# A change to a kernel

A Trainium2 kernel in raw Bass for eight cores. Each change is traced through the code before it is run; then its result is given, and at the end why.

## The kernel

This version passes the check below. Parts that the changes do not touch are left out, as marked.

~~~python
import numpy as np
from contextlib import ExitStack
import concourse.bass as bass
import concourse.mybir as mybir
from concourse.bass_utils import run_bass_kernel_spmd
F32 = mybir.dt.float32
BF16 = mybir.dt.bfloat16
AF = mybir.ActivationFunctionType
ALU = mybir.AluOpType
D = 1024
NCH = 8
H = 16
W = 128
WPS = 32
STW = 4
EPS = 1e-5
NEG = -1.0e30
NP = 3
NT = 4
NM = 8
NR = 5
def build_program(n_windows=64):
    assert n_windows % STW == 0
    NW = n_windows
    NST = NW // STW
    TOK = NW * W
    nc = bass.Bass("TRN2", target_bir_lowering=False)
    x_h = nc.dram_tensor("x", [TOK, D], F32, kind="ExternalInput").ap()
    xt_h = nc.dram_tensor("xt", [NST, 128, NCH, STW * W], F32, kind="ExternalInput").ap()
    wq_h = nc.dram_tensor("Wq", [D, D], F32, kind="ExternalInput").ap()
    wk_h = nc.dram_tensor("Wk", [D, D], F32, kind="ExternalInput").ap()
    wv_h = nc.dram_tensor("Wv", [D, D], F32, kind="ExternalInput").ap()
    wo_h = nc.dram_tensor("Wo", [D, D], F32, kind="ExternalInput").ap()
    wft_h = nc.dram_tensor("WfT", [D, D], F32, kind="ExternalInput").ap()
    bq_h = nc.dram_tensor("bq", [128, NCH], F32, kind="ExternalInput").ap()
    bk_h = nc.dram_tensor("bk", [128, NCH], F32, kind="ExternalInput").ap()
    bv_h = nc.dram_tensor("bv", [128, NCH], F32, kind="ExternalInput").ap()
    bo_h = nc.dram_tensor("bo", [D], F32, kind="ExternalInput").ap()
    bf_h = nc.dram_tensor("bf", [D], F32, kind="ExternalInput").ap()
    vrt_h = nc.dram_tensor("VrT", [32, D], F32, kind="ExternalInput").ap()
    ct_h = nc.dram_tensor("CT", [32, D], F32, kind="ExternalInput").ap()
    out_h = nc.dram_tensor("out", [TOK, D], F32, kind="ExternalOutput").ap()
    ctx = ExitStack()
    def S(*a):
        return ctx.enter_context(nc.sbuf_tensor(*a))
    def P(*a):
        return ctx.enter_context(nc.psum_tensor(*a))
    def sem(name):
        return ctx.enter_context(nc.semaphore(name))
# ... lines 50 to 53 left out
    wt = S("wt", [128, NCH, D], BF16)
# ... lines 55 to 61 left out
    xT = S("xT", [128, 2, NCH, STW * W], BF16)
    qT = S("qT", [128, 2, NCH, STW * W], BF16)
    kT = S("kT", [128, NCH, 2 * STW * W], BF16)
    v_sb = S("v_sb", [128, 2 * STW, D], BF16)
    ms = S("ms", [128, NM, 2 * W], F32)
    pr = S("pr", [128, NP, D], BF16)
    pT = S("pT", [128, NT, NCH, W], BF16)
    ao = S("ao", [128, D], BF16)
    aoT = S("aoT", [128, NCH, W], BF16)
    bo_bc = S("bo_bc", [128, D], F32)
    x2b = S("x2b", [128, D], BF16)
    x2T = S("x2T", [128, NCH, W], BF16)
    res = S("res", [128, NR, D], F32)
    mneg = S("mneg", [128, 2, H], F32)
    sums = S("sums", [128, 2, H], F32)
    rec = S("rec", [128, 2, H], F32)
    bst = S("bst", [128, 2, 2, 2, 6], F32)
    mv = S("mv", [128, 2, 2, 2], F32)
    negm = S("negm", [128, 2, 2, 1], F32)
    lnv = S("lnv", [128, 2, 2, 1], F32)
    rstd = S("rstd", [128, 2, 2, 1], F32)
    nmr = S("nmr", [128, 2, 2, 1], F32)
    raw = [w[:].rearrange("p c f -> p (c f)").bitcast(F32)[:, i * D:(i + 1) * D]
           for w in (wt, wo) for i in range(4)]
    ct = xT[0:32, 0, 4:6, :].rearrange("p c f -> p (c f)")
    vrt = xT[0:32, 0, 6:8, :].rearrange("p c f -> p (c f)")
    bvx = x2T
    wf_st = [v_sb[:, i:i + 2, :].rearrange("p a f -> p (a f)").bitcast(F32) for i in (4, 6)]
    wf_st += [res[:, 3, :], res[:, 4, :]]
    dn = [P(f"dn{i}", [128, 512], F32) for i in range(4)]
    sh = [P(f"sh{i}", [128, 512], F32) for i in range(4)]
    all8 = dn + sh
    s_const = sem("s_const")
    s_zero = sem("s_zero")
    s_bias = sem("s_bias")
    s_raw = [sem(f"s_raw{i}") for i in range(8)]
    s_ca = sem("s_ca")
    s_cd = sem("s_cd")
    s_cp = sem("s_cp")
    s_p = sem("s_p")
    s_pa = sem("s_pa")
    s_pd = sem("s_pd")
    s_cv = sem("s_cv")
    s_bf = sem("s_bf")
    s_bo = sem("s_bo")
# ... lines 107 to 109 left out
    s_dense = sem("s_dense")
# ... lines 111 to 122 left out
    s_x2b = sem("s_x2b")
    s_x2t = sem("s_x2t")
    s_x2 = sem("s_x2")
    s_y1p = sem("s_y1p")
    s_y2p = sem("s_y2p")
    s_out = sem("s_out")
    s_res = [sem(f"s_res{i}") for i in range(NR)]
    s_st = [sem(f"s_st{i}") for i in range(NR)]
    def first(w):
        return w % WPS == 0
    chunks = []
# ... lines 134 to 137 left out
    place = {c: i for i, c in enumerate(chunks)}
    def home(i):
        return i % 8 if i < 28 else i % 4
    def landed(i):
        return 16 * (i // 8 + 1 if i < 28 else 4 + (i - 28) // 4 + 1)
    def cast_from(i):
        kind, c = chunks[i]
        if kind in "xy":
            return xt_h["xy".index(kind), :, 2 * c:2 * c + 2, :].rearrange("p c f -> p (c f)")
        return {"q": wq_h, "k": wk_h, "v": wv_h, "o": wo_h}[kind][c * 128:(c + 1) * 128, :]
    def cast_to(i):
        kind, c = chunks[i]
        if kind in "xy":
            return xT[:, "xy".index(kind), 2 * c:2 * c + 2, :].rearrange("p c f -> p (c f)")
        return {"q": wq, "k": wk, "v": wv, "o": wo}[kind][:, c, :]
    def wait_cast(e, i):
        if i >= 28:
            e.wait_ge(s_cp, i - 27)
        else:
            e.wait_ge(s_cd if i % 2 == 0 else s_ca, i // 2 + 1)
    def quad_banks(j):
        return sh[0:2] if j in (0, 3) else sh[2:4]
    number, evicted_by, nth = {}, {}, {}
    by_number = []
    def count(g, engine):
        number[g] = len(by_number)
        by_number.append(g)
        evicted_by[g] = engine
        nth[g] = 1 + sum(1 for o in by_number[:-1] if evicted_by[o] is engine)
    def qkv_group(st, i):
        if i < 16:
            return ("QK"[i % 2], st, i // 2)
        return ("V", st, (i - 16) // 2, (i - 16) % 2)
    def qkv_groups(s, a, b):
        st = s // STW + 1
        if st >= NST:
            return []
        return [qkv_group(st, 6 * (s % STW) + i) for i in range(a, b)]
    def fold_chunks(s, place):
        return {(1, 3): [0], (1, 4): [1], (1, 5): [2], (1, 6): [3],
                (2, 1): [4], (2, 2): [5], (2, 3): [6], (2, 4): [7]}.get((s, place), [])
    def wo_first(s):
        return s >= NW - STW
    def count_qkv(g):
        count(g, "DVE" if g[0] == "K" or (g[0] == "V" and g[3] == 1) else "ACT")
    def count_fold(s, place):
        for c in fold_chunks(s, place):
            count(("E", c, 0), "DVE")
            count(("E", c, 1), "DVE")
    for s in range(NW + 2):
        for g in qkv_groups(s, 0, 2):
# ... lines 189 to 193 left out
        for g in qkv_groups(s, 3, 4):
            count_qkv(g)
        count_fold(s, 3)
        for g in qkv_groups(s, 4, 6):
            count_qkv(g)
        count_fold(s, 4)
        if s >= 2 and not wo_first(s):
            count(("WF", s - 2, 0), "DVE")
            count(("WF", s - 2, 1), "DVE")
        count_fold(s, 5)
        if s == 1:
            count(("B", 0), "DVE")
            count(("B", 1), "DVE")
        if 1 <= s <= NW:
            count(("WO", s - 1, 0), "DVE")
            count(("WO", s - 1, 1), "DVE")
        if s >= 2 and wo_first(s):
            count(("WF", s - 2, 0), "DVE")
            count(("WF", s - 2, 1), "DVE")
        count_fold(s, 6)
    with ctx:
        block = ctx.enter_context(nc.Block())
        @block.sync
        def _(e):
            def load_chunk(i):
                if i >= 5:
                    e.wait_ge(s_raw[home(i - 5)], landed(i - 5))
                if i >= 28:
                    wait_cast(e, i - 4)
                elif i >= 8:
                    wait_cast(e, i - 8)
                e.dma_start(out=raw[home(i)], in_=cast_from(i)).then_inc(s_raw[home(i)], 16)
            for i in range(36):
                load_chunk(i)
                if i == 9:
                    for src, dst in [(bq_h, bqc), (bk_h, bkc), (bv_h, bvc)]:
                        e.dma_start(out=dst[:], in_=src[:, :]).then_inc(s_bias, 16)
            e.dma_start(out=res[:, 0, :], in_=x_h[0:W, :]).then_inc(s_res[0], 16)
            e.dma_start(out=bo_bc[:], in_=bo_h.rearrange("(o f) -> o f", o=1).broadcast_to([128, D])
                        ).then_inc(s_bo, 16)
            def load_wf(c):
                if c >= 4:
                    e.wait_ge(s_dd, nth["E", c - 4, 1])
                e.dma_start(out=wf_st[c % 4], in_=wft_h[c * 128:(c + 1) * 128, :]).then_inc(s_wf[c % 4], 16)
            def transpose_p(n):
                e.wait_ge(s_e, 4 * (n + 1))
                if n >= NT:
                    e.wait_ge(s_av, (n - NT) // 2 + 1)
                e.dma_start_transpose(pT[:, n % NT], pr[:, n % NP, :]).then_inc(s_pt[n % NT], 16)
            def transpose_x2(w):
                e.wait_ge(s_x2b, w + 1)
                if w >= 1:
                    e.wait_ge(s_dense, number["WF", w - 1, 1] + 1)
                e.dma_start_transpose(x2T[:], x2b[:]).then_inc(s_x2t, 16)
            for s in range(NW + 3):
                if s >= 3:
                    w = s - 3
                    e.wait_ge(s_out, w + 1)
                    e.dma_start(out=out_h[w * W:(w + 1) * W, :], in_=res[:, w % NR, :]
                                ).then_inc(s_st[w % NR], 16)
                if 2 <= s <= NW + 1 and not wo_first(s - 1):
                    transpose_x2(s - 2)
                if s == 2:
                    load_wf(6)
                    load_wf(7)
                if s < NW:
                    transpose_p(4 * s)
                if s == 0:
                    load_chunk(36)
                    load_chunk(37)
                if 1 <= s <= NW:
                    w = s - 1
                    e.wait_ge(s_ao, 2 * w + 2)
                    if w >= 1:
                        e.wait_ge(s_dense, number["WO", w - 1, 1] + 1)
                    e.dma_start_transpose(aoT[:], ao[:]).then_inc(s_aot, 16)
                if s < NW:
                    transpose_p(4 * s + 1)
                if s == 0:
                    load_chunk(38)
                    load_chunk(39)
                if s + 1 < NW:
                    w = s + 1
                    if w >= NR:
                        e.wait_ge(s_st[w % NR], 16 * (w // NR))
                    elif w >= 3:
                        e.wait_ge(s_dd, nth["E", w + 3, 1])
                    e.dma_start(out=res[:, w % NR, :], in_=x_h[w * W:(w + 1) * W, :]
                                ).then_inc(s_res[w % NR], 16)
                if s < NW:
                    transpose_p(4 * s + 2)
                if s == 1:
                    load_wf(4)
                if s < NW:
                    transpose_p(4 * s + 3)
                if s == 0:
                    for c in range(4):
                        load_wf(c)
                if s == 1:
                    load_wf(5)
                if 1 <= s <= NW and wo_first(s):
                    transpose_x2(s - 1)
            for i in range(NR):
                e.wait_ge(s_st[i], 16 * ((NW - 1 - i) // NR + 1))
        @block.tensor
        def _(e):
            def free_bank(g):
                n = number[g]
                if n >= 4:
                    o = by_number[n - 4]
                    e.wait_ge(s_da if evicted_by[o] == "ACT" else s_dd, nth[o])
                return dn[n % 4]
            def project_q(st, co):
                bank = free_bank(("Q", st, co))
                for ci in range(NCH):
                    t = e.matmul(bank[:], wq[:, ci, co * 128:(co + 1) * 128], xT[:, st % 2, ci, :],
                                 start=(ci == 0), stop=(ci == NCH - 1))
                t.then_inc(s_dense, 1)
            def project_k(st, co):
                bank = free_bank(("K", st, co))
                for ci in range(NCH):
                    t = e.matmul(bank[:], wk[:, ci, co * 128:(co + 1) * 128], xT[:, st % 2, ci, :],
                                 start=(ci == 0), stop=(ci == NCH - 1))
                t.then_inc(s_dense, 1)
            def project_v(st, tc, half):
                bank = free_bank(("V", st, tc, half))
                for ci in range(NCH):
                    t = e.matmul(bank[:], xT[:, st % 2, ci, tc * W:(tc + 1) * W],
                                 wv[:, ci, half * 512:(half + 1) * 512],
                                 start=(ci == 0), stop=(ci == NCH - 1))
                t.then_inc(s_dense, 1)
            def project(s, a, b):
                for g in qkv_groups(s, a, b):
                    if s % STW == 0 and a == 0 and g[0] == "Q":
                        if g[1] == 1:
                            wait_cast(e, place["y", 3])
                        else:
                            e.wait_ge(s_xt[g[1] % 2], 64 * ((g[1] - 2) // 2 + 1))
                    if g[0] == "Q":
                        project_q(g[1], g[2])
                    elif g[0] == "K":
                        project_k(g[1], g[2])
                    else:
                        project_v(g[1], g[2], g[3])
            def fold(s, place):
                for c in fold_chunks(s, place):
                    if c == 0:
                        e.wait_ge(s_cv, 32)
                    for half in range(2):
                        bank = free_bank(("E", c, half))
                        e.matmul(bank[:], vrt[:, c * 128:(c + 1) * 128],
                                 ct[:, half * 512:(half + 1) * 512], start=True, stop=True
                                 ).then_inc(s_dense, 1)
            def scores(w, j):
                sc = quad_banks(j)
                if w % STW == 0 and w > 0 and j == 0:
                    e.wait_ge(s_da, nth["Q", w // STW, NCH - 1])
                    e.wait_ge(s_dd, nth["K", w // STW, NCH - 1])
                if w == 0 and j == 0:
                    e.wait_ge(s_pa, 12)
                    e.wait_ge(s_pd, 12)
                if j == 0 and w > 0:
                    e.wait_ge(s_t, H * w)
                elif j == 2:
                    e.wait_ge(s_t, H * w + 8)
                elif j == 3 and w > 0:
                    e.wait_ge(s_ao, 2 * w)
                elif j == 3:
                    e.wait_ge(s_t, 4)
                for hp in range(2):
                    co = 2 * j + hp
                    at = 256 * hp
                    cur = (w % 8) * W
                    for r in range(2):
                        rows = slice(64 * r, 64 * r + 64)
                        q_sl = qT[rows, (w // STW) % 2, co, (w % STW) * W:(w % STW + 1) * W]
                        if first(w):
                            e.matmul(sc[r][:, at + W:at + 2 * W], q_sl, kT[rows, co, cur:cur + W],
                                     start=True, stop=True).then_inc(s_s, 1)
                        elif w % 8 == 0:
                            e.matmul(sc[r][:, at:at + W], q_sl, kT[rows, co, 7 * W:8 * W],
                                     start=True, stop=True)
                            e.matmul(sc[r][:, at + W:at + 2 * W], q_sl, kT[rows, co, cur:cur + W],
                                     start=True, stop=True).then_inc(s_s, 1)
                        else:
                            e.matmul(sc[r][:, at:at + 2 * W], q_sl, kT[rows, co, cur - W:cur + W],
                                     start=True, stop=True).then_inc(s_s, 1)
            def attend(w):
                e.wait_ge(s_t, H * (w + 1) + 4 if w + 1 < NW else H * NW)
                if w % STW == 0 and w > 0:
                    e.wait_ge(s_da, nth["V", w // STW, 3, 0])
                    e.wait_ge(s_dd, nth["V", w // STW, 3, 1])
                for b in range(2):
                    for j in range(2 * b, 2 * b + 2):
# ... lines 388 to 400 left out
            def ffn(w):
                if w == 0:
                    e.wait_ge(s_dd, nth["E", 7, 1])
                e.wait_ge(s_x2t, 16 * (w + 1))
                for half in range(2):
                    bank = free_bank(("WF", w, half))
                    for ci in range(NCH):
                        t = e.matmul(bank[:], x2T[:, ci, :], wt[:, ci, half * 512:(half + 1) * 512],
                                     start=(ci == 0), stop=(ci == NCH - 1))
                    t.then_inc(s_dense, 1)
            def out_proj(w):
                e.wait_ge(s_aot, 16 * (w + 1))
                for half in range(2):
                    bank = free_bank(("WO", w, half))
                    for ci in range(NCH):
                        t = e.matmul(bank[:], aoT[:, ci, :], wo[:, ci, half * 512:(half + 1) * 512],
                                     start=(ci == 0), stop=(ci == NCH - 1))
                    t.then_inc(s_dense, 1)
            for m in range(3):
                for ci in range(NCH):
                    if m == 0 and ci % 2 == 0:
                        wait_cast(e, place["x", ci // 2])
                    wait_cast(e, place["qkv"[m], ci])
                    for b in range(8):
                        if m > 0 and ci == 0:
                            e.wait_ge(s_pa if b % 2 == 0 else s_pd, 4 * (m - 1) + b // 2 + 1)
                        if m < 2:
                            t = e.matmul(all8[b][:], (wq, wk)[m][:, ci, b * 128:(b + 1) * 128],
# ... lines 429 to 434 left out
                        if ci == NCH - 1:
                            t.then_inc(s_p, 1)
            for s in range(NW + 2):
                if s < NW:
# ... lines 439 to 447 left out
                fold(s, 3)
                if s < NW:
                    scores(s, 2)
                    scores(s, 3)
                project(s, 4, 6)
                fold(s, 4)
                if s >= 2 and not wo_first(s):
                    ffn(s - 2)
                fold(s, 5)
                if s == 1:
                    e.wait_ge(s_bvx, 1)
                    wait_cast(e, place["o", 7])
                    for half in range(2):
                        bank = free_bank(("B", half))
                        for ci in range(NCH):
                            t = e.matmul(bank[:], bvx[:, ci, :], wo[:, ci, half * 512:(half + 1) * 512],
                                         start=(ci == 0), stop=(ci == NCH - 1))
                        t.then_inc(s_dense, 1)
                if 1 <= s <= NW:
                    out_proj(s - 1)
                if s >= 2 and wo_first(s):
                    ffn(s - 2)
                fold(s, 6)
        @block.scalar
        def _(e):
            def evict_q(st, co):
                g = ("Q", st, co)
                e.wait_ge(s_dense, number[g] + 1)
                e.activation(qT[:, st % 2, co, :], dn[number[g] % 4][:], AF.Identity,
                             bias=bqc[:, co:co + 1], scale=1.0).then_inc(s_da, 1)
            def evict_v(st, tc):
                g = ("V", st, tc, 0)
                e.wait_ge(s_dense, number[g] + 1)
                e.copy(v_sb[:, (st * STW + tc) % 8, 0:512], dn[number[g] % 4][:]).then_inc(s_da, 1)
            def evict_first(m):
                for b in range(0, 8, 2):
                    e.wait_ge(s_p, 8 * m + b + 1)
                    if m == 0:
                        if b == 0:
                            e.wait_ge(s_bias, 48)
                        e.activation(qT[:, 0, b, :], all8[b][:], AF.Identity, bias=bqc[:, b:b + 1],
                                     scale=1.0).then_inc(s_pa, 1)
                    elif m == 1:
                        e.activation(kT[:, b, 0:STW * W], all8[b][:], AF.Identity,
                                     bias=bkc[:, b:b + 1], scale=1.0).then_inc(s_pa, 1)
                    else:
                        e.copy(v_sb[:, b // 2, 0:512], all8[b][:]).then_inc(s_pa, 1)
            def evict(s, a, b):
                for g in qkv_groups(s, a, b):
                    if g[0] == "Q":
                        evict_q(g[1], g[2])
                    elif g[0] == "V" and g[3] == 0:
                        evict_v(g[1], g[2])
            def exps(w, j):
                n = 4 * w + j
                lo = W if first(w) else 0
                if n >= NP:
                    m = n - NP
                    e.wait_ge(s_pt[m % NT], 16 * (m // NT + 1))
                if j == 0 and w >= 2:
                    e.wait_ge(s_rec, w - 1)
                for hh in range(4):
                    h = 4 * j + hh
                    i = H * w + h
                    e.wait_ge(s_t, i + 1)
                    e.activation(pr[:, n % NP, 256 * hh + lo:256 * hh + 256], ms[:, i % NM, lo:2 * W],
                                 AF.Exp, bias=mneg[:, w % 2, h:h + 1], scale=-1.0,
                                 accum_out=sums[:, w % 2, h:h + 1]).then_inc(s_e, 1)
            def norm_factors(k, w, s_read, read):
                p = w % 2
                if w >= 2:
                    e.wait_ge(s_read, read)
                e.wait_ge(s_bn[k], 4 * w + 3)
                e.activation(lnv[:, k, p, :], mv[:, k, p, 1:2], AF.Ln, bias=eps_c[:], scale=1.0
                             ).then_inc(s_rs[k], 1)
                e.wait_ge(s_rs[k], 3 * w + 1)
                e.activation(rstd[:, k, p, :], lnv[:, k, p, :], AF.Exp, scale=-0.5).then_inc(s_rs[k], 1)
                e.wait_ge(s_rs[k], 3 * w + 2)
                e.wait_ge(s_bn[k], 4 * w + 4)
                e.activation(nmr[:, k, p, :], negm[:, k, p, :], AF.Identity, scale=rstd[:, k, p, :]
                             ).then_inc(s_rs[k], 1)
            def first_norm(w):
                norm_factors(0, w, s_x2, w - 1)
                if w >= 1:
                    e.wait_ge(s_x2t, 16 * w)
                e.wait_ge(s_rs[0], 3 * w + 3)
                e.activation(x2b[:], res[:, w % NR, :], AF.Identity, bias=nmr[:, 0, w % 2, :],
                             scale=rstd[:, 0, w % 2, :]).then_inc(s_x2b, 1)
            for i in range(1, 28, 2):
                e.wait_ge(s_raw[home(i)], landed(i))
                e.copy(cast_to(i), raw[home(i)]).then_inc(s_ca, 1)
                if chunks[i] == ("k", 1):
                    evict_first(0)
                if chunks[i] == ("v", 1):
                    evict_first(1)
            evict_first(2)
            e.wait_ge(s_const, 2)
            e.wait_ge(s_zero, 1)
            for s in range(NW + 2):
                if 2 <= s <= NW + 1 and not wo_first(s - 1):
                    first_norm(s - 2)
                if s < NW:
                    exps(s, 0)
                evict(s, 0, 2)
                if s < NW:
                    exps(s, 1)
                evict(s, 2, 4)
                if s < NW:
                    exps(s, 2)
                evict(s, 4, 6)
                if s < NW:
                    exps(s, 3)
                if 1 <= s <= NW and wo_first(s):
                    first_norm(s - 1)
                if s >= 2:
                    norm_factors(1, s - 2, s_out, s - 3)
        @block.vector
        def _(e):
            def evict_k(st, co):
                g = ("K", st, co)
                at = (st % 2) * STW * W
                e.wait_ge(s_dense, number[g] + 1)
                e.tensor_scalar(out=kT[:, co, at:at + STW * W], in0=dn[number[g] % 4][:],
                                scalar1=bkc[:, co:co + 1], scalar2=None, op0=ALU.add
                                ).then_inc(s_dd, 1)
            def evict_v(st, tc):
                g = ("V", st, tc, 1)
                e.wait_ge(s_dense, number[g] + 1)
                e.tensor_copy(out=v_sb[:, (st * STW + tc) % 8, 512:1024], in_=dn[number[g] % 4][:]
                              ).then_inc(s_dd, 1)
            def evict(s, a, b):
                for g in qkv_groups(s, a, b):
                    if g[0] == "K":
                        evict_k(g[1], g[2])
                    elif g[0] == "V" and g[3] == 1:
                        evict_v(g[1], g[2])
            def evict_first(m):
                for b in range(1, 8, 2):
                    e.wait_ge(s_p, 8 * m + b + 1)
                    if m == 0:
                        if b == 1:
                            e.wait_ge(s_bias, 48)
                        e.tensor_scalar(out=qT[:, 0, b, :], in0=all8[b][:], scalar1=bqc[:, b:b + 1],
                                        scalar2=None, op0=ALU.add).then_inc(s_pd, 1)
                    elif m == 1:
                        e.tensor_scalar(out=kT[:, b, 0:STW * W], in0=all8[b][:],
                                        scalar1=bkc[:, b:b + 1], scalar2=None, op0=ALU.add
                                        ).then_inc(s_pd, 1)
                    else:
                        e.tensor_copy(out=v_sb[:, b // 2, 512:1024], in_=all8[b][:]).then_inc(s_pd, 1)
            def fold(s, place):
                for c in fold_chunks(s, place):
                    if c == 0:
                        e.wait_ge(s_cp, 12)
                    e.wait_ge(s_wf[c % 4], 16 * (c // 4 + 1))
                    for half in range(2):
                        g = ("E", c, half)
                        hs = slice(half * 512, (half + 1) * 512)
                        e.wait_ge(s_dense, number[g] + 1)
                        e.tensor_tensor(out=wt[:, c, hs], in0=dn[number[g] % 4][:],
                                        in1=wf_st[c % 4][:, hs], op=ALU.add).then_inc(s_dd, 1)
            def mask_max(w, j):
                n = 4 * w + j
                lo = W if first(w) else 0
                e.wait_ge(s_s, 4 * n + 4)
                for hh in range(4):
                    h = 4 * j + hh
                    i = H * w + h
                    if i >= NM:
                        e.wait_ge(s_e, i - NM + 1)
                    at = 256 * (hh // 2)
                    e.tensor_tensor_reduce(
                        out=ms[:, i % NM, lo:2 * W], in0=quad_banks(j)[hh % 2][:, at + lo:at + 2 * W],
                        in1=mask[:, lo:2 * W], scale=-0.125, scalar=3.0e38, op0=ALU.add, op1=ALU.min,
                        accum_out=mneg[:, w % 2, h:h + 1]).then_inc(s_t, 1)
            def normalise(w):
# ... lines 624 to 628 left out
                for b in range(2):
                    e.wait_ge(s_av, 2 * w + b + 1)
                    e.tensor_tensor(
# ... lines 632 to 634 left out
                        op=ALU.mult).then_inc(s_ao, 1)
            def add_and_stats(k, w, kind, s_pre):
                p = w % 2
                y = res[:, w % NR, :]
                e.wait_ge(s_pre, w + 1)
                for half in range(2):
                    g = (kind, w, half)
                    hs = slice(half * 512, (half + 1) * 512)
                    e.wait_ge(s_dense, number[g] + 1)
                    e.scalar_tensor_tensor(out=y[:, hs], in0=dn[number[g] % 4][:], scalar=1.0,
                                           in1=y[:, hs], op0=ALU.mult, op1=ALU.add).then_inc(s_dd, 1)
                for half in range(2):
                    e.wait_ge(s_dd, nth[kind, w, half])
                    e.bn_stats(bst[:, k, p, half, :], y[:, half * 512:(half + 1) * 512]
                               ).then_inc(s_bn[k], 1)
                e.wait_ge(s_bn[k], 4 * w + 2)
                if w >= 2:
                    e.wait_ge(s_rs[k], 3 * (w - 2) + 3)
                e.bn_aggr(mv[:, k, p, :], bst[:, k, p, :, :]).then_inc(s_bn[k], 1)
                e.wait_ge(s_bn[k], 4 * w + 3)
                e.tensor_scalar(out=negm[:, k, p, :], in0=mv[:, k, p, 0:1], scalar1=-1.0, scalar2=None,
                                op0=ALU.mult).then_inc(s_bn[k], 1)
            for i in range(0, 28, 2):
                e.wait_ge(s_raw[home(i)], landed(i))
                e.tensor_copy(out=cast_to(i), in_=raw[home(i)]).then_inc(s_cd, 1)
                if chunks[i] == ("q", 6):
                    e.memset(pr[:], 0.0).then_inc(s_zero, 1)
                    e.wait_ge(s_bias, 48)
                    e.tensor_copy(out=bvx[:], in_=bvc[:].unsqueeze(2).broadcast_to([128, NCH, W])
                                  ).then_inc(s_bvx, 1)
                if chunks[i] == ("k", 0):
                    evict_first(0)
                if chunks[i] == ("v", 0):
                    evict_first(1)
            evict_first(2)
            e.wait_ge(s_const, 3)
            for s in range(NW + 2):
                if s < NW:
                    mask_max(s, 0)
                    mask_max(s, 1)
                evict(s, 0, 2)
# ... lines 676 to 680 left out
                fold(s, 3)
                if s < NW:
                    mask_max(s, 2)
                    mask_max(s, 3)
                evict(s, 4, 6)
                fold(s, 4)
                if s >= 2 and not wo_first(s):
                    add_and_stats(1, s - 2, "WF", s_y2p)
                fold(s, 5)
                if s == 1:
                    e.wait_ge(s_bo, 16)
                    for half in range(2):
                        g = ("B", half)
                        hs = slice(half * 512, (half + 1) * 512)
                        e.wait_ge(s_dense, number[g] + 1)
                        e.tensor_tensor(out=bcomb_bc[:, hs], in0=dn[number[g] % 4][:],
                                        in1=bo_bc[:, hs], op=ALU.add).then_inc(s_dd, 1)
                if 1 <= s <= NW:
                    add_and_stats(0, s - 1, "WO", s_y1p)
                if s >= 2 and wo_first(s):
                    add_and_stats(1, s - 2, "WF", s_y2p)
                fold(s, 6)
        @block.gpsimd
        def _(e):
            e.memset(mask[:], 0.0).then_inc(s_const, 1)
            e.memset(eps_c[:], EPS).then_inc(s_const, 1)
            e.wait_ge(s_const, 2)
            e.affine_select(out=mask[:, W:2 * W], in_=mask[:, W:2 * W], compare_op=ALU.is_ge, fill=NEG,
                            base=0, pattern=[[-1, 128]], channel_multiplier=1).then_inc(s_const, 1)
            for i in range(28, 40):
                if chunks[i] == ("o", 0):
                    wait_cast(e, place["v", 2])
                    wait_cast(e, place["v", 3])
                e.wait_ge(s_raw[home(i)], landed(i))
                e.tensor_copy(out=cast_to(i), in_=raw[home(i)]).then_inc(s_cp, 1)
            e.wait_ge(s_p, 24)
            e.dma_start(out=ct, in_=ct_h[:, :]).then_inc(s_cv, 16)
            e.dma_start(out=vrt, in_=vrt_h[:, :]).then_inc(s_cv, 16)
            e.dma_start(out=bffn_bc[:], in_=bf_h.rearrange("(o f) -> o f", o=1).broadcast_to([128, D])
                        ).then_inc(s_bf, 16)
            def load_x(st, i):
                e.dma_start(out=xT[:, st % 2, 2 * i:2 * i + 2, :], in_=xt_h[st, :, 2 * i:2 * i + 2, :]
                            ).then_inc(s_xt[st % 2], 16)
            def second_input(w):
                y = res[:, w % NR, :]
                e.wait_ge(s_x2b, w + 1)
                e.tensor_scalar(out=y, in0=y, scalar1=rstd[:, 0, w % 2, :], scalar2=nmr[:, 0, w % 2, :],
                                op0=ALU.mult, op1=ALU.add).then_inc(s_x2, 1)
                e.wait_ge(s_x2, w + 1)
                e.tensor_tensor(out=y, in0=y, in1=bffn_bc[:], op=ALU.add).then_inc(s_y2p, 1)
            for s in range(NW + 2):
                st = s // STW + 2
                if st < NST:
                    if s % STW == 0 and s > 0:
                        e.wait_ge(s_dense, number["V", st - 2, 3, 1] + 1)
                    if s == 3:
                        e.wait_ge(s_dense, number["E", 7, 1] + 1)
                        load_x(st, 2)
                    if s != 2:
                        load_x(st, s % STW)
                if s == 2:
                    e.wait_ge(s_bf, 16)
                if 2 <= s <= NW + 1 and not wo_first(s - 1):
                    second_input(s - 2)
                if s < NW:
                    y = res[:, s % NR, :]
                    if s == 1:
                        e.wait_ge(s_dd, nth["B", 1])
                        e.wait_ge(s_res[0], 16)
                        e.tensor_tensor(out=res[:, 0, :], in0=res[:, 0, :], in1=bcomb_bc[:], op=ALU.add
                                        ).then_inc(s_y1p, 1)
                    if s >= 1:
                        e.wait_ge(s_res[s % NR], 16 * (s // NR + 1))
                        e.tensor_tensor(out=y, in0=y, in1=bcomb_bc[:], op=ALU.add).then_inc(s_y1p, 1)
                if 1 <= s <= NW and wo_first(s):
                    second_input(s - 1)
                if 2 <= s <= NW + 1:
                    w = s - 2
                    y = res[:, w % NR, :]
                    e.wait_ge(s_rs[1], 3 * w + 3)
                    e.tensor_scalar(out=y, in0=y, scalar1=rstd[:, 1, w % 2, :], scalar2=nmr[:, 1, w % 2, :],
                                    op0=ALU.mult, op1=ALU.add).then_inc(s_out, 1)
    mybir.codegen_inst_isa_subclasses(nc)
    return nc
def kernel(L0_attn_x, L0_attn_Wq, L0_attn_bq, L0_attn_Wk, L0_attn_bk,
           L0_attn_Wv, L0_attn_bv, L0_attn_Wo, L0_attn_bo,
           L0_ffn_W, L0_ffn_b, L0_ffn_V_r, L0_ffn_C):
    x = np.ascontiguousarray(np.asarray(L0_attn_x, dtype=np.float32))
    B, SL, DM = x.shape
# ... lines 770 to 773 left out
    def columns(b):
        return np.ascontiguousarray(np.asarray(b, np.float32).reshape(NCH, 128).T)
# ... lines 776 to 796 left out
    res = run_bass_kernel_spmd(nc, in_maps, core_ids=list(range(n_cores)))
# ... lines 798 to 801 left out
~~~

## The check

Each version is built for the chip and then run in the instruction-level simulator with its race detector on. The run must end, and the outputs must be finite and agree with the reference within bounds. A version can fail by a data race, a semaphore race, a deadlock, NaN or inf, wrong values, a read of memory that it has not written, or a refusal by the build. The simulator fills memory that was never written with NaN and refuses most reads of bytes that still belong to an earlier tile. The race detector takes semaphore waits and drains, with what follows from them, as order. Queue order serves between TensorE's matmuls and transposes, except in the row-tile case below; on another engine it does not order a compute instruction's write after an earlier compute instruction's read, whatever the distance. It also counts as data races, when nothing orders them, two engines on one PSUM bank and 32-partition quadrant, reads included; two matmuls from different row tiles of one tiling mode into one bank and quadrant; and two Pool instructions in which different Q7 cores both read or both write the same 16 partitions, the cores being counted from each operand's start partition. A wait on an engine's compute instruction covers its earlier compute instructions. Most reads of SBUF or PSUM bytes last written under another tensor's name are refused, padding included.

## Change 1, to the kernel above

~~~diff
--- before.py
+++ after.py
@@ -69,6 +69,7 @@
     ao = S("ao", [128, D], BF16)
     aoT = S("aoT", [128, NCH, W], BF16)
     bo_bc = S("bo_bc", [128, D], F32)
+    vrt = S("vrt", [32, D], BF16)
     x2b = S("x2b", [128, D], BF16)
     x2T = S("x2T", [128, NCH, W], BF16)
     res = S("res", [128, NR, D], F32)
@@ -83,9 +84,9 @@
     nmr = S("nmr", [128, 2, 2, 1], F32)
     raw = [w[:].rearrange("p c f -> p (c f)").bitcast(F32)[:, i * D:(i + 1) * D]
            for w in (wt, wo) for i in range(4)]
-    ct = xT[0:32, 0, 4:6, :].rearrange("p c f -> p (c f)")
-    vrt = xT[0:32, 0, 6:8, :].rearrange("p c f -> p (c f)")
+    ct = x2b[0:32, :]
     bvx = x2T
+    x2T_tail = xT[:, 0, 0:2, :].rearrange("p c f -> p (c f)").rearrange("p (c f) -> p c f", f=W)
     wf_st = [v_sb[:, i:i + 2, :].rearrange("p a f -> p (a f)").bitcast(F32) for i in (4, 6)]
     wf_st += [res[:, 3, :], res[:, 4, :]]
     dn = [P(f"dn{i}", [128, 512], F32) for i in range(4)]
@@ -151,10 +152,12 @@
             return xT[:, "xy".index(kind), 2 * c:2 * c + 2, :].rearrange("p c f -> p (c f)")
         return {"q": wq, "k": wk, "v": wv, "o": wo}[kind][:, c, :]
     def wait_cast(e, i):
-        if i >= 28:
-            e.wait_ge(s_cp, i - 27)
+        if i >= 32:
+            e.wait_ge(s_cp, i - 31)
         else:
             e.wait_ge(s_cd if i % 2 == 0 else s_ca, i // 2 + 1)
+    def x2T_of(w):
+        return x2T_tail if w >= TAIL - 2 and w % 2 == 1 else x2T
     def quad_banks(j):
         return sh[0:2] if j in (0, 3) else sh[2:4]
     number, evicted_by, nth = {}, {}, {}
@@ -174,10 +177,15 @@
             return []
         return [qkv_group(st, 6 * (s % STW) + i) for i in range(a, b)]
     def fold_chunks(s, place):
-        return {(1, 3): [0], (1, 4): [1], (1, 5): [2], (1, 6): [3],
-                (2, 1): [4], (2, 2): [5], (2, 3): [6], (2, 4): [7]}.get((s, place), [])
-    def wo_first(s):
-        return s >= NW - STW
+        return {(1, 5): [0], (1, 6): [1], (2, 1): [2, 3], (2, 2): [4], (2, 3): [5, 6],
+                (2, 4): [7]}.get((s, place), [])
+    TAIL = NW - STW
+    def ffn_of(s):
+        if s < TAIL:
+            return [s - 2] if s >= 2 else []
+        if s == TAIL:
+            return []
+        return [s - 3] if s <= NW else [s - 3, s - 2]
     def count_qkv(g):
         count(g, "DVE" if g[0] == "K" or (g[0] == "V" and g[3] == 1) else "ACT")
     def count_fold(s, place):
@@ -197,9 +205,9 @@
         for g in qkv_groups(s, 4, 6):
             count_qkv(g)
         count_fold(s, 4)
-        if s >= 2 and not wo_first(s):
-            count(("WF", s - 2, 0), "DVE")
-            count(("WF", s - 2, 1), "DVE")
+        for w in ffn_of(s):
+            count(("WF", w, 0), "DVE")
+            count(("WF", w, 1), "DVE")
         count_fold(s, 5)
         if s == 1:
             count(("B", 0), "DVE")
@@ -207,30 +215,24 @@
         if 1 <= s <= NW:
             count(("WO", s - 1, 0), "DVE")
             count(("WO", s - 1, 1), "DVE")
-        if s >= 2 and wo_first(s):
-            count(("WF", s - 2, 0), "DVE")
-            count(("WF", s - 2, 1), "DVE")
         count_fold(s, 6)
     with ctx:
         block = ctx.enter_context(nc.Block())
         @block.sync
         def _(e):
             def load_chunk(i):
-                if i >= 5:
-                    e.wait_ge(s_raw[home(i - 5)], landed(i - 5))
+                if i >= 3:
+                    e.wait_ge(s_raw[home(i - 3)], landed(i - 3))
                 if i >= 28:
                     wait_cast(e, i - 4)
                 elif i >= 8:
                     wait_cast(e, i - 8)
                 e.dma_start(out=raw[home(i)], in_=cast_from(i)).then_inc(s_raw[home(i)], 16)
-            for i in range(36):
+            for i in range(34):
                 load_chunk(i)
                 if i == 9:
                     for src, dst in [(bq_h, bqc), (bk_h, bkc), (bv_h, bvc)]:
                         e.dma_start(out=dst[:], in_=src[:, :]).then_inc(s_bias, 16)
-            e.dma_start(out=res[:, 0, :], in_=x_h[0:W, :]).then_inc(s_res[0], 16)
-            e.dma_start(out=bo_bc[:], in_=bo_h.rearrange("(o f) -> o f", o=1).broadcast_to([128, D])
-                        ).then_inc(s_bo, 16)
             def load_wf(c):
                 if c >= 4:
                     e.wait_ge(s_dd, nth["E", c - 4, 1])
@@ -242,25 +244,29 @@
                 e.dma_start_transpose(pT[:, n % NT], pr[:, n % NP, :]).then_inc(s_pt[n % NT], 16)
             def transpose_x2(w):
                 e.wait_ge(s_x2b, w + 1)
-                if w >= 1:
+                if w >= TAIL - 1:
+                    e.wait_ge(s_dense, number["WF", w - 2, 1] + 1)
+                elif w >= 1:
                     e.wait_ge(s_dense, number["WF", w - 1, 1] + 1)
-                e.dma_start_transpose(x2T[:], x2b[:]).then_inc(s_x2t, 16)
+                e.dma_start_transpose(x2T_of(w)[:, :, :], x2b[:]).then_inc(s_x2t, 16)
             for s in range(NW + 3):
-                if s >= 3:
-                    w = s - 3
+                for w in ffn_of(s - 1):
                     e.wait_ge(s_out, w + 1)
                     e.dma_start(out=out_h[w * W:(w + 1) * W, :], in_=res[:, w % NR, :]
                                 ).then_inc(s_st[w % NR], 16)
-                if 2 <= s <= NW + 1 and not wo_first(s - 1):
+                if 2 <= s <= NW + 1:
                     transpose_x2(s - 2)
+                if s == 2:
+                    load_wf(5)
+                if s < NW:
+                    transpose_p(4 * s)
                 if s == 2:
                     load_wf(6)
                     load_wf(7)
-                if s < NW:
-                    transpose_p(4 * s)
                 if s == 0:
+                    load_chunk(34)
+                    load_chunk(35)
                     load_chunk(36)
-                    load_chunk(37)
                 if 1 <= s <= NW:
                     w = s - 1
                     e.wait_ge(s_ao, 2 * w + 2)
@@ -270,8 +276,12 @@
                 if s < NW:
                     transpose_p(4 * s + 1)
                 if s == 0:
+                    load_chunk(37)
                     load_chunk(38)
                     load_chunk(39)
+                    e.dma_start(out=res[:, 0, :], in_=x_h[0:W, :]).then_inc(s_res[0], 16)
+                    e.dma_start(out=bo_bc[:], in_=bo_h.rearrange("(o f) -> o f", o=1).broadcast_to(
+                        [128, D])).then_inc(s_bo, 16)
                 if s + 1 < NW:
                     w = s + 1
                     if w >= NR:
@@ -282,17 +292,15 @@
                                 ).then_inc(s_res[w % NR], 16)
                 if s < NW:
                     transpose_p(4 * s + 2)
-                if s == 1:
-                    load_wf(4)
                 if s < NW:
                     transpose_p(4 * s + 3)
                 if s == 0:
-                    for c in range(4):
-                        load_wf(c)
+                    load_wf(0)
+                    load_wf(1)
                 if s == 1:
-                    load_wf(5)
-                if 1 <= s <= NW and wo_first(s):
-                    transpose_x2(s - 1)
+                    load_wf(2)
+                    load_wf(3)
+                    load_wf(4)
             for i in range(NR):
                 e.wait_ge(s_st[i], 16 * ((NW - 1 - i) // NR + 1))
         @block.tensor
@@ -326,6 +334,7 @@
                 for g in qkv_groups(s, a, b):
                     if s % STW == 0 and a == 0 and g[0] == "Q":
                         if g[1] == 1:
+                            wait_cast(e, place["y", 2])
                             wait_cast(e, place["y", 3])
                         else:
                             e.wait_ge(s_xt[g[1] % 2], 64 * ((g[1] - 2) // 2 + 1))
@@ -405,7 +414,7 @@
                 for half in range(2):
                     bank = free_bank(("WF", w, half))
                     for ci in range(NCH):
-                        t = e.matmul(bank[:], x2T[:, ci, :], wt[:, ci, half * 512:(half + 1) * 512],
+                        t = e.matmul(bank[:], x2T_of(w)[:, ci, :], wt[:, ci, half * 512:(half + 1) * 512],
                                      start=(ci == 0), stop=(ci == NCH - 1))
                     t.then_inc(s_dense, 1)
             def out_proj(w):
@@ -451,8 +460,8 @@
                     scores(s, 3)
                 project(s, 4, 6)
                 fold(s, 4)
-                if s >= 2 and not wo_first(s):
-                    ffn(s - 2)
+                for w in ffn_of(s):
+                    ffn(w)
                 fold(s, 5)
                 if s == 1:
                     e.wait_ge(s_bvx, 1)
@@ -465,8 +474,6 @@
                         t.then_inc(s_dense, 1)
                 if 1 <= s <= NW:
                     out_proj(s - 1)
-                if s >= 2 and wo_first(s):
-                    ffn(s - 2)
                 fold(s, 6)
         @block.scalar
         def _(e):
@@ -533,18 +540,19 @@
                 e.wait_ge(s_rs[0], 3 * w + 3)
                 e.activation(x2b[:], res[:, w % NR, :], AF.Identity, bias=nmr[:, 0, w % 2, :],
                              scale=rstd[:, 0, w % 2, :]).then_inc(s_x2b, 1)
-            for i in range(1, 28, 2):
+            for i in range(1, 32, 2):
+                if i == 29:
+                    evict_first(2)
                 e.wait_ge(s_raw[home(i)], landed(i))
                 e.copy(cast_to(i), raw[home(i)]).then_inc(s_ca, 1)
                 if chunks[i] == ("k", 1):
                     evict_first(0)
                 if chunks[i] == ("v", 1):
                     evict_first(1)
-            evict_first(2)
             e.wait_ge(s_const, 2)
             e.wait_ge(s_zero, 1)
             for s in range(NW + 2):
-                if 2 <= s <= NW + 1 and not wo_first(s - 1):
+                if 2 <= s <= NW + 1:
                     first_norm(s - 2)
                 if s < NW:
                     exps(s, 0)
@@ -557,10 +565,8 @@
                 evict(s, 4, 6)
                 if s < NW:
                     exps(s, 3)
-                if 1 <= s <= NW and wo_first(s):
-                    first_norm(s - 1)
-                if s >= 2:
-                    norm_factors(1, s - 2, s_out, s - 3)
+                for w in ffn_of(s):
+                    norm_factors(1, w, s_out, w - 1)
         @block.vector
         def _(e):
             def evict_k(st, co):
@@ -598,7 +604,7 @@
             def fold(s, place):
                 for c in fold_chunks(s, place):
                     if c == 0:
-                        e.wait_ge(s_cp, 12)
+                        e.wait_ge(s_cp, 8)
                     e.wait_ge(s_wf[c % 4], 16 * (c // 4 + 1))
                     for half in range(2):
                         g = ("E", c, half)
@@ -654,7 +660,9 @@
                 e.wait_ge(s_bn[k], 4 * w + 3)
                 e.tensor_scalar(out=negm[:, k, p, :], in0=mv[:, k, p, 0:1], scalar1=-1.0, scalar2=None,
                                 op0=ALU.mult).then_inc(s_bn[k], 1)
-            for i in range(0, 28, 2):
+            for i in range(0, 32, 2):
+                if i == 28:
+                    evict_first(2)
                 e.wait_ge(s_raw[home(i)], landed(i))
                 e.tensor_copy(out=cast_to(i), in_=raw[home(i)]).then_inc(s_cd, 1)
                 if chunks[i] == ("q", 6):
@@ -666,7 +674,6 @@
                     evict_first(0)
                 if chunks[i] == ("v", 0):
                     evict_first(1)
-            evict_first(2)
             e.wait_ge(s_const, 3)
             for s in range(NW + 2):
                 if s < NW:
@@ -684,8 +691,8 @@
                     mask_max(s, 3)
                 evict(s, 4, 6)
                 fold(s, 4)
-                if s >= 2 and not wo_first(s):
-                    add_and_stats(1, s - 2, "WF", s_y2p)
+                for w in ffn_of(s):
+                    add_and_stats(1, w, "WF", s_y2p)
                 fold(s, 5)
                 if s == 1:
                     e.wait_ge(s_bo, 16)
@@ -697,8 +704,6 @@
                                         in1=bo_bc[:, hs], op=ALU.add).then_inc(s_dd, 1)
                 if 1 <= s <= NW:
                     add_and_stats(0, s - 1, "WO", s_y1p)
-                if s >= 2 and wo_first(s):
-                    add_and_stats(1, s - 2, "WF", s_y2p)
                 fold(s, 6)
         @block.gpsimd
         def _(e):
@@ -707,15 +712,13 @@
             e.wait_ge(s_const, 2)
             e.affine_select(out=mask[:, W:2 * W], in_=mask[:, W:2 * W], compare_op=ALU.is_ge, fill=NEG,
                             base=0, pattern=[[-1, 128]], channel_multiplier=1).then_inc(s_const, 1)
-            for i in range(28, 40):
-                if chunks[i] == ("o", 0):
-                    wait_cast(e, place["v", 2])
-                    wait_cast(e, place["v", 3])
+            e.dma_start(out=ct, in_=ct_h[:, :]).then_inc(s_cv, 16)
+            e.dma_start(out=vrt[:], in_=vrt_h[:, :]).then_inc(s_cv, 16)
+            wait_cast(e, place["v", 2])
+            wait_cast(e, place["v", 3])
+            for i in range(32, 40):
                 e.wait_ge(s_raw[home(i)], landed(i))
                 e.tensor_copy(out=cast_to(i), in_=raw[home(i)]).then_inc(s_cp, 1)
-            e.wait_ge(s_p, 24)
-            e.dma_start(out=ct, in_=ct_h[:, :]).then_inc(s_cv, 16)
-            e.dma_start(out=vrt, in_=vrt_h[:, :]).then_inc(s_cv, 16)
             e.dma_start(out=bffn_bc[:], in_=bf_h.rearrange("(o f) -> o f", o=1).broadcast_to([128, D])
                         ).then_inc(s_bf, 16)
             def load_x(st, i):
@@ -731,16 +734,14 @@
             for s in range(NW + 2):
                 st = s // STW + 2
                 if st < NST:
-                    if s % STW == 0 and s > 0:
+                    if s == 0:
+                        e.wait_ge(s_p, 24)
+                    elif s % STW == 0:
                         e.wait_ge(s_dense, number["V", st - 2, 3, 1] + 1)
-                    if s == 3:
-                        e.wait_ge(s_dense, number["E", 7, 1] + 1)
-                        load_x(st, 2)
-                    if s != 2:
-                        load_x(st, s % STW)
+                    load_x(st, s % STW)
                 if s == 2:
                     e.wait_ge(s_bf, 16)
-                if 2 <= s <= NW + 1 and not wo_first(s - 1):
+                if 2 <= s <= NW + 1:
                     second_input(s - 2)
                 if s < NW:
                     y = res[:, s % NR, :]
@@ -752,10 +753,7 @@
                     if s >= 1:
                         e.wait_ge(s_res[s % NR], 16 * (s // NR + 1))
                         e.tensor_tensor(out=y, in0=y, in1=bcomb_bc[:], op=ALU.add).then_inc(s_y1p, 1)
-                if 1 <= s <= NW and wo_first(s):
-                    second_input(s - 1)
-                if 2 <= s <= NW + 1:
-                    w = s - 2
+                for w in ffn_of(s):
                     y = res[:, w % NR, :]
                     e.wait_ge(s_rs[1], 3 * w + 3)
                     e.tensor_scalar(out=y, in0=y, scalar1=rstd[:, 1, w % 2, :], scalar2=nmr[:, 1, w % 2, :],
~~~

### Trace

1. The hunks in order.
 - New tensor `vrt` [32, D] BF16. `ct` moves from xT into `x2b[0:32, :]`. `x2T_tail` views xT slot 0, chunks 0 and 1.
 - `wait_cast` splits at 32, so s_cp now counts only the o chunks. `x2T_of` selects the FFN operand.
 - `fold_chunks` is respread: (1,5):0, (1,6):1, (2,1):2,3, (2,2):4, (2,3):5,6, (2,4):7. `wo_first` gives way to `TAIL` and `ffn_of`; the group numbering follows.
 - Sync: depth 3 in `load_chunk`, 34 chunks up front, res[0] and bo_bc later, stores by `ffn_of(s - 1)`, new x2 transpose waits, `load_wf` moved.
 - PE: a second y wait, `x2T_of`, ffn order.
 - ACT and DVE: casts up to 31, `evict_first(2)` before 28/29, norm order.
 - Pool: ct and vrt loaded first, o casts only, x loads regular.

2. Space. Lines 50 to 53 are evidently the four weights and 55 to 61 the seven small names, but their dtypes are not printed.
 - KiB per partition: five weights 80; xT, qT, kT, v_sb 64; ms 8; pr 6; pT 8; ao, aoT, x2b, x2T 8; bo_bc 4; res 20. That is 198 KiB = 202752 bytes.
 - The small statistics and bias columns come to roughly 772 bytes.
 - bcomb_bc, bffn_bc and mask add 9 KiB if all are F32. That is 212740 bytes before, and 2048 more would pass the limit of about 208 KiB. If bffn_bc is BF16 (a Pool-queue DMA may cast, as the Trainium skill states on its DMA page), the new total is 212740 bytes and fits.
 - The total cannot be closed from the printed lines. A refusal stays possible.

3. Casts. Lines 134 to 137 are left out; the index uses fit x, q, k, v below 28, y at 28..31 and o at 32..39.
 - y2 = 30 is a DVE cast and y3 = 31 an ACT cast. Each engine casts in increasing i, and `project` waits for both 30 and 31, which cover 28 and 29.
 - Load 34 waits cast 30 and load 36 waits s_cp 1 (chunk 32). Chunk 39 waits s_cp 4.
 - Pool needs chunk 34 for s_cp 3, and sync issued that load after only transpose_p(0).
 - Does `evict_first(2)` before 28 block? Its s_p values need v casts 20..27, all issued earlier by both engines. No cycle. `wait_ge(s_cp, 8)` matches eight o casts.

4. Pool x loads. At s = 0 `e.wait_ge(s_p, 24)` covers all first projections, the readers of xT slot 0, before `load_x(2, 0)`. Four loads give s_xt[0] = 64, which `project` awaits at s = 4. vrt and ct no longer live in xT, so the removed wait on E7 there is not needed for xT.

5. Staging of WfT. wf4 sits in v_sb[4:6]. Could V(1,0), evicted at s = 2, overwrite it before E4 is added? V(1,0,0) comes after E5 and E6, so its bank waits for E5 half 0's eviction, which DVE does after E4. Ordered. wf6 and wf7 sit in res[3] and res[4]; the x loads there wait for E6 and E7. Ordered.

6. `ct = x2b[0:32, :]`: who else writes x2b, and when?
 - Writer 1: Pool's `e.dma_start(out=ct, in_=ct_h[:, :]).then_inc(s_cv, 16)` at the start. PE waits `s_cv, 32` at c == 0, so the loads reach the first fold in order.
 - Readers: `e.matmul(bank[:], vrt[...], ct[:, half * 512:(half + 1) * 512], ...)` for c = 0..7. Chunk 0 is at (1,5), chunk 1 at (1,6), and chunks 2 to 7 at s = 2, the last at place 4.
 - Writer 2: ACT at s = 2 begins with `first_norm(s - 2)`, that is w = 0: `e.activation(x2b[:], res[:, 0, :], ...).then_inc(s_x2b, 1)`. It covers all 128 partitions and so the whole of ct.

7. What holds that activation back? For w = 0, `norm_factors(0, 0, ...)` waits s_bn[0] >= 3, s_rs[0] >= 1 and 2, then s_bn[0] >= 4; `first_norm` waits s_rs[0] >= 3. The s_x2t wait applies only for w >= 1.
 - s_bn[0] comes from DVE's `add_and_stats(0, 0, "WO", s_y1p)` at s = 1, which waits on the WO groups of window 0. PE issues those before fold(1, 6), hence before chunks 1 to 7.
 - Do earlier ACT instructions carry an order? At s = 1 they are exps(1, 0) to exps(1, 3) and evictions of st = 1 groups, waiting on mask_max of window 1, on earlier P transposes (`s_pt`) and on dense groups of s = 1. None needs a fold of s = 2.
 - So no wait puts the overwrite after the reads of chunks 2 to 7.

8. Does PE instead always read after the overwrite, so that the result is ordered but wrong?
 - At chunk 2, half 0, PE waits only the bank four groups back, plus whatever it has already awaited for scores. The counting order at the end of s = 1 is WO, WO, E1, E1; then at s = 2 Q6, K6. If fold(2, 1) follows those two, its first group waits E1 half 0, a DVE eviction that does not wait on x2b.
 - Lines 439 to 447 (PE) and 189 to 193 (counting) are left out, so the exact place of fold(2, 1) is inferred.
 - Chunk 1 at (1,6) is firm: it is printed last in s = 1, and its bank waits lie on s = 1 groups. Its matmul reads ct right after WO 0, while `first_norm(0)` needs only WO 0 and its statistics. ACT's write has no wait on E1, and PE has no wait on s_x2b. That pair is unordered on every schedule.
 - Later folds that wait a Q6 eviction follow the overwrite and read the normalised x2 in place of CT; the numbers would be wrong too.

9. Is there a hidden shelter in `if w == 0: e.wait_ge(s_dd, nth["E", 7, 1])` in ffn? That delays PE's use of wt, not ACT's write. `transpose_x2(0)` only follows the write. Neither orders it.

10. Tail. With NW = 64, TAIL = 60.
 - ffn_of(60) is empty, ffn_of(61) = [58], ffn_of(64) = [61], ffn_of(65) = [62, 63]: each window once.
 - x2T_tail serves w = 59, 61, 63. xT slot 0 was last read for st = 14 by s = 55, and transpose_x2(59) waits WF 57, counted at s = 59. Ordered. It is a view of xT itself, so the name matches.
 - transpose_x2(61) waits WF 59, the prior user of that buffer. Sound.

11. Weighing. The space total may exceed the limit if every broadcast is F32, but that is unproved. The overwrite of ct by `first_norm(0)`, unordered with the chunk 1 matmul and followed by wrong folds, holds on every schedule and is met by s = 2. The forecast is a data race between ACT's write of x2b and PE's reads of ct.

Verdict before the run: it fails with a data race (chance of passing: 4 in 100).

### Result

The version failed with a data race.

~~~text
RaceCondition: Single-core race (core 0)
WRITE(x2b) without proper synchronization with prior op READ(x2b) which is PE instruction #397, but this WRITE is only synchronized with PE instructions through #370.
Prior Instruction I-2055 :  PE Matmult out=[dt.float32@dn2_set:[[512, 128], [1, 512]]] in=[dt.bfloat16@x2b_set:[[1024, 32], [1, 512]], dt.bfloat16@vrt_set+256:[[1024, 32], [1, 128]]] start_tensor_calc=True stop_tensor_calc=True tile_size=(32, 128) tile_position=(0, 0)  update:S[s_dense]++1
Current Instruction I-11410 : ACT Activation out=[dt.bfloat16@x2b_set:[[1024, 128], [1, 1024]]] in=[dt.float32@res_set:[[5120, 128], [1, 1024]], dt.float32@nmr_set:[[4, 128], [1, 1]], dt.float32@rstd_set:[[4, 128], [1, 1]], 0] func=ActivationFunctionType.Identity  update:S[s_x2b]++1
~~~

## Trying a fix

Step 7 found it. PE #397 reads `vrt` at offset 256, so it is chunk 2, half 0; I-11410 is `first_norm(0)`, ordered only through #370. `ct` needs bytes that stay unwritten until E7: `wt[0:32, 7, :]`, each half overwritten only after its last read.

~~~diff
--- before.py
+++ after.py
@@ -85,5 +85,5 @@
     raw = [w[:].rearrange("p c f -> p (c f)").bitcast(F32)[:, i * D:(i + 1) * D]
            for w in (wt, wo) for i in range(4)]
-    ct = x2b[0:32, :]
+    ct = wt[0:32, 7, :]
     bvx = x2T
     x2T_tail = xT[:, 0, 0:2, :].rearrange("p c f -> p (c f)").rearrange("p (c f) -> p c f", f=W)
@@ -713,5 +713,4 @@
             e.affine_select(out=mask[:, W:2 * W], in_=mask[:, W:2 * W], compare_op=ALU.is_ge, fill=NEG,
                             base=0, pattern=[[-1, 128]], channel_multiplier=1).then_inc(s_const, 1)
-            e.dma_start(out=ct, in_=ct_h[:, :]).then_inc(s_cv, 16)
             e.dma_start(out=vrt[:], in_=vrt_h[:, :]).then_inc(s_cv, 16)
             wait_cast(e, place["v", 2])
@@ -720,4 +719,6 @@
                 e.wait_ge(s_raw[home(i)], landed(i))
                 e.tensor_copy(out=cast_to(i), in_=raw[home(i)]).then_inc(s_cp, 1)
+            e.wait_ge(s_cp, 8)
+            e.dma_start(out=ct, in_=ct_h[:, :]).then_inc(s_cv, 16)
             e.dma_start(out=bffn_bc[:], in_=bf_h.rearrange("(o f) -> o f", o=1).broadcast_to([128, D])
                         ).then_inc(s_bf, 16)
~~~

Waiting for `s_cp` 8 puts the load of `ct` after the last use of the raw buffers in `wt`. DVE writes each half of chunk 7 only after the E7 matmul that last reads that half of `ct`. DVE's first fold already needs the same casts, so no cycle should arise, and no space is added. The remaining risk is a second fault behind the first, in the moved loads, the left-out order of places 1 and 2, or the tail. Chance of passing: 85 in 100.

The patched version passed the check.

The run confirms that `wt[0:32, 7, :]` holds `ct` safely through the last fold and that no second fault shows; the patched version was not run on a chip. The patch cures the fault and takes no space. It gives up the early load of `ct`, which now follows the eight o casts; `vrt` still loads first. The wait for `s_cp` 8 was not tested apart from the move.

## Why change 1 failed

The deciding rule is the check's: a write on one engine needs a wait path from an earlier read on another, and queue order on PE gives ACT none. In the starting kernel `ct` lay in xT, and Pool's `e.wait_ge(s_dense, number["E", 7, 1] + 1)` held back the x load over it; `first_norm(0)` had no such wait.

On a chip the engines run independently, so chunks 2 to 7 can multiply x2 instead of CT; not run.

The trace in hindsight. Steps 6 and 7 decided it: `ct` shares x2b, and nothing holds `first_norm(0)` for the later folds.

Step 8 is right that no wait orders chunk 1 and the overwrite on any schedule, though its matmuls follow WO 0 directly in PE's queue, while ACT still waits for additions, statistics and three small activations. Unordered is right; the order of events is not fixed. Step 11's "followed by wrong folds" holds too: the first group of chunk 3 waits for the eviction of Q6, which ACT queues after `first_norm(0)`.

Step 8's placing of `fold(2, 1)` rested on left-out lines. Bank dn2 bears it out: with six projection groups a step, groups 0 to 19 are counted by the end of s = 1, Q6 and K6 are 20 and 21, and 22 falls in dn2.

Step 2's doubt over space is settled: the version built with `vrt` added, and the patched version adds no tensor.

To carry over. When a constant operand moves into a buffer that a later phase writes, find the last read of each part of the constant and check that the first write over that part is ordered after it, by a wait of its own, an explicit drain or a chain of waits; a wait that protected the old place does not move along.
